# Modulation phase: conditioning vectors computed as rows per vector, with weight loads split by vector and columns made by transposes

A Trainium2 kernel in raw Bass, reviewed for correctness before it was run.

## The reference

~~~python
import numpy as np
import jax
import jax.numpy as jnp
def _softmax(x, axis=-1):
    return jax.nn.softmax(x, axis=axis)
def _gelu(x):
    return jax.nn.gelu(x, approximate=True)
def _silu(x):
    return jax.nn.silu(x)
def _sigmoid(x):
    return jax.nn.sigmoid(x)
def _layernorm(x, axis=-1, eps=1e-05):
    m = jnp.mean(x, axis=axis, keepdims=True)
    v = jnp.var(x, axis=axis, keepdims=True)
    return (x - m) / jnp.sqrt(v + eps)
def _scatter_add(tgt, idx, src, axis=0):
    return tgt.at[idx].add(src)
def _segment_sum(src, seg, n):
    return jax.ops.segment_sum(src, seg, n)
kernel_name = 'mk_cond_seq_d1_seqx_r2_a3c5b6'
def setup_inputs(seed: int=0):
    np.random.seed(seed)
    _w = jnp.asarray
    def _rec_inputs():
        import jax
        import jax.numpy as jnp
        _rk = jax.random.key(seed)
        x = -0.0003482 + 1 * jax.random.normal(jax.random.fold_in(_rk, 1), (2, 2048, 576), jnp.float32)
        _lenS = 2048 - jax.random.randint(jax.random.fold_in(_rk, 7), (2,), 0, max(1, 2048 // 4) + 1, jnp.int32)
        _lenS2 = 2048 - jax.random.randint(jax.random.fold_in(_rk, 8), (2,), 0, max(1, 2048 // 4) + 1, jnp.int32)
        cond_1152 = 0.00257642 + 1.0011 * jax.random.normal(jax.random.fold_in(_rk, 11), (2, 576), jnp.float32)
        return (x, cond_1152)
    x, cond_1152 = _rec_inputs()
    def _L0_cond_setup():
        import jax, jax.numpy as jnp
        import numpy as np
        H = 576
        NH = 16
        HD = H // NH
        MLP = int(H * 4.0)
        EPS = 1e-06
        def _ln(z, scale=None):
            m = jnp.mean(z, axis=-1, keepdims=True)
            v = jnp.mean(jnp.square(z - m), axis=-1, keepdims=True)
            y = (z - m) * jax.lax.rsqrt(v + EPS)
            if scale is not None:
                y = y * scale
            return y
        key = jax.random.key(seed)
        ks = jax.random.split(key, 16)
        B, N = (16, 512)
        x = jax.random.normal(ks[0], (B, N, H), dtype=jnp.float32)
        c = jax.random.normal(ks[1], (B, H), dtype=jnp.float32)
        def xav(k, fan_in, fan_out):
            lim = np.sqrt(6.0 / (fan_in + fan_out))
            return jax.random.uniform(k, (fan_in, fan_out), jnp.float32, -lim, lim)
        w_mod = 0.02 * jax.random.normal(ks[2], (H, 6 * H), dtype=jnp.float32)
        b_mod = 0.02 * jax.random.normal(ks[3], (6 * H,), dtype=jnp.float32)
        w_qkv = xav(ks[4], H, 3 * H)
        b_qkv = jnp.zeros((3 * H,), jnp.float32)
        g_q = jnp.ones((HD,), jnp.float32)
        g_k = jnp.ones((HD,), jnp.float32)
        w_proj = xav(ks[5], H, H)
        b_proj = jnp.zeros((H,), jnp.float32)
        w1 = xav(ks[6], H, MLP)
        b1 = jnp.zeros((MLP,), jnp.float32)
        w2 = xav(ks[7], MLP, H)
        b2 = jnp.zeros((H,), jnp.float32)
        return dict(x=x, c=c, w_mod=w_mod, b_mod=b_mod, w_qkv=w_qkv, b_qkv=b_qkv, g_q=g_q, g_k=g_k, w_proj=w_proj, b_proj=b_proj, w1=w1, b1=b1, w2=w2, b2=b2)
    _L0_cond_all = _L0_cond_setup()
    _L0_cond_in = {k: v for k, v in _L0_cond_all.items() if k in ('w_mod', 'b_mod', 'w_qkv', 'b_qkv', 'g_q', 'g_k', 'w_proj', 'b_proj', 'w1', 'b1', 'w2', 'b2')}
    del _L0_cond_all
    return {'x': x, 'cond_1152': cond_1152, 'L0_cond_w_mod': _L0_cond_in['w_mod'], 'L0_cond_b_mod': _L0_cond_in['b_mod'], 'L0_cond_w_qkv': _L0_cond_in['w_qkv'], 'L0_cond_b_qkv': _L0_cond_in['b_qkv'], 'L0_cond_g_q': _L0_cond_in['g_q'], 'L0_cond_g_k': _L0_cond_in['g_k'], 'L0_cond_w_proj': _L0_cond_in['w_proj'], 'L0_cond_b_proj': _L0_cond_in['b_proj'], 'L0_cond_w1': _L0_cond_in['w1'], 'L0_cond_b1': _L0_cond_in['b1'], 'L0_cond_w2': _L0_cond_in['w2'], 'L0_cond_b2': _L0_cond_in['b2']}
def reference(x, cond_1152, L0_cond_w_mod, L0_cond_b_mod, L0_cond_w_qkv, L0_cond_b_qkv, L0_cond_g_q, L0_cond_g_k, L0_cond_w_proj, L0_cond_b_proj, L0_cond_w1, L0_cond_b1, L0_cond_w2, L0_cond_b2):
    import jax
    import jax.numpy as jnp
    def _L0_cond_ref(x, c, w_mod, b_mod, w_qkv, b_qkv, g_q, g_k, w_proj, b_proj, w1, b1, w2, b2):
        import jax, jax.numpy as jnp
        import numpy as np
        H = 576
        NH = 16
        HD = H // NH
        MLP = int(H * 4.0)
        EPS = 1e-06
        def _ln(z, scale=None):
            m = jnp.mean(z, axis=-1, keepdims=True)
            v = jnp.mean(jnp.square(z - m), axis=-1, keepdims=True)
            y = (z - m) * jax.lax.rsqrt(v + EPS)
            if scale is not None:
                y = y * scale
            return y
        B, N, _ = x.shape
        mod = jax.nn.swish(c) @ w_mod + b_mod
        sh_msa, sc_msa, g_msa, sh_mlp, sc_mlp, g_mlp = jnp.split(mod, 6, axis=1)
        xn = _ln(x) * (1 + sc_msa[:, None, :]) + sh_msa[:, None, :]
        qkv = xn @ w_qkv + b_qkv
        qkv = qkv.reshape(B, N, 3, NH, HD).transpose(2, 0, 3, 1, 4)
        q, k, v = (qkv[0], qkv[1], qkv[2])
        q = _ln(q, g_q)
        k = _ln(k, g_k)
        attn = jax.nn.softmax(jnp.einsum('bhqd,bhkd->bhqk', q, k) * HD ** (-0.5), axis=-1)
        o = jnp.einsum('bhqk,bhkd->bhqd', attn, v)
        o = o.transpose(0, 2, 1, 3).reshape(B, N, H) @ w_proj + b_proj
        x = x + g_msa[:, None, :] * o
        xn2 = _ln(x) * (1 + sc_mlp[:, None, :]) + sh_mlp[:, None, :]
        h = jax.nn.gelu(xn2 @ w1 + b1, approximate=True)
        x = x + g_mlp[:, None, :] * (h @ w2 + b2)
        return x
    x = _L0_cond_ref(x, cond_1152, L0_cond_w_mod, L0_cond_b_mod, L0_cond_w_qkv, L0_cond_b_qkv, L0_cond_g_q, L0_cond_g_k, L0_cond_w_proj, L0_cond_b_proj, L0_cond_w1, L0_cond_b1, L0_cond_w2, L0_cond_b2)
    return x
_drawn_inputs = setup_inputs
def setup_inputs(seed=0):
    import zlib
    import numpy as np
    out = dict(_drawn_inputs(seed))
    spreads = {'L0_cond_b_qkv': (0.0, 0.33),
     'L0_cond_g_q': (1.0, 0.6),
     'L0_cond_g_k': (1.0, 0.6),
     'L0_cond_b_proj': (0.0, 0.289),
     'L0_cond_b1': (0.0, 0.361),
     'L0_cond_b2': (0.0, 0.329)}
    factors = {'L0_cond_b_mod': 4.309}
    for name, (base, spread) in spreads.items():
        noise = np.random.default_rng([zlib.crc32(name.encode()), seed]).standard_normal(out[name].shape)
        drawn = base * np.exp(spread * noise) if base else spread * noise
        out[name] = jnp.asarray(drawn.astype(out[name].dtype))
    for name, factor in factors.items():
        out[name] = (out[name] * factor).astype(out[name].dtype)
    return out
~~~

## The kernel before

This version passed the check below.

Parts that the change does not touch are left out, as marked.

~~~python
import concourse.bass as bass
import numpy as np
from concourse import mybir
from contextlib import ExitStack
F32 = mybir.dt.float32
F32R = mybir.dt.float32r
F16 = mybir.dt.float16
BF16 = mybir.dt.bfloat16
I32 = mybir.dt.int32
ALU = mybir.AluOpType
ACT = mybir.ActivationFunctionType
AX = mybir.AxisListType
B, N, H = 2, 2048, 576
NH = 16
HD = H // NH
MLP = 4 * H
EPS = 1e-6
P = 128
KF = H // P
KT = H - KF * P
KC = KF + 1
CH = 512
TPC = CH // P
NCH = N // CH
NT = N // P
GH = 4
NG = NH // GH
GW = GH * HD
QK = 2 * GH
VW = 2 * HD + 1
VP = VW + 1
RW = HD + 1
RP = RW + 1
SW = 3 * HD + 1
SP = 112
FT = MLP // P
HALF = H // 2
WS = 64.0
STEPS = NT // 2
UNITS = GH * NCH
LAG = 3
NP = 4
SAFE = 64.0
def bcast(ap, axis, n):
    v = ap.unsqueeze(axis)
    shape = list(v.shape)
    shape[axis] = n
    return v.broadcast_to(shape)
class Cut:
    def __init__(self, w, bias, out, cols, thirds=False):
        self.w, self.bias, self.out, self.cols, self.thirds = w, bias, out, cols, thirds
    def part(self, p0, p1, slot, c0):
# ... lines 53 to 58 left out
class Cutter:
    PIECE = KC * H
    STAGE = PIECE + 2 * H
    def __init__(self, nc, ctx, tag, stage, mats, w2=None, w2s=None):
        sem = lambda n: ctx.enter_context(nc.semaphore(tag + n))
# ... lines 64 to 71 left out
        self.landed = [sem(f"landed{i}") for i in range(2)]
        self.high, self.low, self.blank = sem("high"), sem("low"), sem("blank")
    def staged(self, s):
        return self.stage[:, s, 0:self.PIECE].rearrange("p (k n) -> p k n", k=KC)
# ... lines 76 to 80 left out
    def loads(self, n):
        if n >= len(self.pieces):
            return 1
        return 3 if self.pieces[n][0].bias is None else 5
    def load(self, sp, n):
        s = n % 2
# ... lines 87 to 94 left out
        sp.dma_start(self.staged(s)[:, 0:KF, :], m.w[0:KF * P, c0:c0 + H].rearrange("(k p) n -> p k n", p=P)).then_inc(self.landed[s], 16)
        for half in range(2):
            sp.dma_start(self.staged(s)[half * KT:(half + 1) * KT, KF, :], m.w[KF * P:H, c0:c0 + H]).then_inc(self.landed[s], 16)
        if m.bias is not None:
            for row in (64, 96):
# ... lines 100 to 102 left out
    def cut_high(self, act, n):
        self.wait_landed(act, n)
        if n >= len(self.pieces):
            _, _, words, high, _ = self.lot(n)
            act.activation(high, words, ACT.Copy, scale=WS).then_inc(self.high, 1)
            return
        (m, c0), s = self.pieces[n], n % 2
        x = self.staged(s)
        for k in range(KF):
            act.activation(m.part(0, P, k, c0), m.grouped(x[:, k, :]), ACT.Copy, scale=WS)
        act.activation(m.part(0, KT, 8, c0), m.grouped(x[0:KT, KF, :]), ACT.Copy, scale=WS)
        if m.bias is not None:
            act.wait_ge(self.blank, 1)
            act.activation(m.part(0, KT, 9, c0), m.grouped(x[0:KT, KF, :]), ACT.Copy, scale=WS)
            act.activation(m.part(64, 65, 9, c0), m.grouped(self.biases[64:65, s, :]), ACT.Copy, scale=WS)
            act.activation(self.bias_hi[96:97, s, :], self.biases[96:97, s, :], ACT.Copy, scale=WS)
        act.activation(self.tails[KT:P, s, :], x[KT:P, KF, :], ACT.Copy, scale=WS).then_inc(self.high, 1)
    def clear(self):
        for m in self.mats:
            if m.bias is not None:
                self.nc.vector.memset(m.out[64:P, 9, :], 0.0).then_inc(self.blank, 1)
    def cut_low(self, dve, n):
        def lower(out, src, hi):
            return self.nc.vector.scalar_tensor_tensor(out=out, in0=src, scalar=WS, in1=hi, op0=ALU.mult, op1=ALU.subtract)
        self.wait_landed(dve, n)
        dve.wait_ge(self.high, n + 1)
        if n >= len(self.pieces):
            _, _, words, high, low = self.lot(n)
            lower(low, words, high).then_inc(self.low, 1)
            return
        (m, c0), s = self.pieces[n], n % 2
        x = self.staged(s)
        for k in range(KF):
            lower(m.part(0, P, KF + k, c0), m.grouped(x[:, k, :]), m.part(0, P, k, c0))
        last = lower(m.part(KT, P, 8, c0), m.grouped(x[KT:P, KF, :]), m.grouped(self.tails[KT:P, s, :]))
        if m.bias is not None:
            last = lower(m.part(96, 97, 9, c0), m.grouped(self.biases[96:97, s, :]), m.grouped(self.bias_hi[96:97, s, :]))
        last.then_inc(self.low, 1)
def modulation(nc, keep, c, w_mod, b_mod, g_q, g_k, b2, gates_dram, w_qkv):
    with ExitStack() as ctx:
        sb = lambda n, s, d: ctx.enter_context(nc.sbuf_tensor(n, s, d))
        sem = lambda n: ctx.enter_context(nc.semaphore(n))
        wm = sb("wm", [P, KC, 6 * H], F32)
        cT = sb("cT", [P, KC, B], F32)
        sT = sb("sT", [P, KC, B], F32)
        eT = sb("eT", [P, KC, B], F32)
        rT = sb("rT", [P, KC, B], F32)
        bcol = sb("bcol", [P, 4, KC], F32)
        gates = sb("gates", [B, 3, H], F32)
        grow = sb("grow", [B, 2, H], F32)
        b2row = sb("b2row", [B, H], F32)
        gain2 = sb("gain2", [P, 2, HD], F32)
        bound = sb("bound", [P, 2], F32)
        pcol = ctx.enter_context(nc.psum_tensor("pcol", [P, 512], F32))
        prow = ctx.enter_context(nc.psum_tensor("prow", [P, 4, 512], F32))
        cutter = Cutter(nc, ctx, "q_", sb("stage", [P, 2, Cutter.STAGE], F32), [w_qkv])
        c_loaded, w_loaded, small_loaded = sem("c_loaded"), sem("wm_loaded"), sem("small_loaded")
        zeroed, exp_ready, silu_step, silu_ready = sem("zeroed"), sem("silu_exp"), sem("silu_step"), sem("silu_ready")
        cols_ready, rows_ready, rows_taken = sem("cols_ready"), sem("rows_ready"), sem("rows_taken")
        col_step, gain_step = sem("col_step"), sem("gain_step")
        ident_zero, gates_ready, gates_stored = sem("ident_zero"), sem("gates_ready"), sem("gates_stored")
        VECS = (0, 1, 3, 4)
        block = ctx.enter_context(nc.Block())
        @block.sync
        def _(sp):
            with nc.allow_non_contiguous_dma(reason="two short vectors"):
                for b in range(B):
                    sp.dma_start(cT[:, 0:KF, b], c[b, 0:KF * P].rearrange("(k p) -> p k", p=P)).then_inc(c_loaded, 16)
                    sp.dma_start(cT[0:KT, KF, b:b + 1], c[b, KF * P:H].rearrange("(p k) -> p k", k=1)).then_inc(c_loaded, 16)
            for k in range(KC):
                rows = P if k < KF else KT
                sp.dma_start(wm[0:rows, k, :], w_mod[k * P:k * P + rows, :]).then_inc(w_loaded, 16)
            for n in range(cutter.count):
                cutter.load(sp, n)
            sp.wait_ge(gates_ready, 2)
            sp.dma_start(gates_dram.rearrange("(b n) -> b n", b=B), gates[:, :, :].rearrange("b v n -> b (v n)")).then_inc(gates_stored, 16)
            sp.wait_ge(gates_stored, 16)
        @block.scalar
        def _(act):
            with nc.allow_non_contiguous_dma(reason="short vectors"):
                for n, vec in enumerate(VECS):
                    v = b_mod[vec * H:(vec + 1) * H]
                    act.dma_start(bcol[:, n, 0:KF], v[0:KF * P].rearrange("(k p) -> p k", p=P)).then_inc(small_loaded, 16)
                    for half in range(2):
                        act.dma_start(bcol[half * KT:(half + 1) * KT, n, KF:KC], v[KF * P:H].rearrange("(p k) -> p k", k=1)).then_inc(small_loaded, 16)
            for n, vec in enumerate((2, 5)):
                act.dma_start(grow[:, n, :], bcast(b_mod[vec * H:(vec + 1) * H], 0, B)).then_inc(small_loaded, 16)
            act.dma_start(b2row[:, :], bcast(b2, 0, B)).then_inc(small_loaded, 16)
            act.dma_start(gain2[:, 0, :], bcast(g_q, 0, P)).then_inc(small_loaded, 16)
            act.dma_start(gain2[:, 1, :], bcast(g_k, 0, P)).then_inc(small_loaded, 16)
            act.wait_ge(zeroed, 1)
            act.wait_ge(c_loaded, 16 * 2 * B)
            act.activation(eT[:, :, :], cT[:, :, :], ACT.Exp, scale=-1.0).then_inc(exp_ready, 1)
            for n in range(cutter.count):
                cutter.cut_high(act, n)
        @block.gpsimd
        def _(pool):
            pool.memset(keep.ident[:, :], 0.0).then_inc(ident_zero, 1)
            pool.memset(keep.ident16[:, :], 0.0).then_inc(ident_zero, 1)
            pool.memset(keep.fold[:, :], 0.0).then_inc(ident_zero, 1)
            pool.memset(keep.power[:, :], -0.5)
            pool.memset(keep.eps[:, :], EPS)
            pool.memset(keep.head_eps[:, :], HD * EPS * WS * WS)
            pool.memset(keep.ones16[:, :], 1.0)
            pool.wait_ge(ident_zero, 3)
            for m in (keep.ident, keep.ident16):
                pool.affine_select(out=m[:, :], in_=m[:, :], compare_op=ALU.not_equal, fill=1.0,
                                   base=0, pattern=[[-1, P]], channel_multiplier=1)
            pool.affine_select(out=keep.fold[:, :], in_=keep.fold[:, :], compare_op=ALU.not_equal, fill=1.0,
                               base=0, pattern=[[-1, RP]], channel_multiplier=1).then_inc(ident_zero, 1)
            pool.wait_ge(ident_zero, 4)
            pool.affine_select(out=keep.fold[:, 0:HD], in_=keep.fold[:, 0:HD], compare_op=ALU.not_equal, fill=1.0,
                               base=-RW, pattern=[[-1, HD]], channel_multiplier=1)
        @block.vector
        def _(dve):
            nc.vector.memset(cT[KT:P, KF, :], 0.0).then_inc(zeroed, 1)
            dve.wait_ge(exp_ready, 1)
            nc.vector.tensor_scalar_add(rT[:, :, :], eT[:, :, :], 1.0).then_inc(silu_step, 1)
            dve.wait_ge(silu_step, 1)
            nc.vector.reciprocal(eT[:, :, :], rT[:, :, :]).then_inc(silu_step, 1)
            dve.wait_ge(silu_step, 2)
            nc.vector.tensor_tensor(sT[:, :, :], cT[:, :, :], eT[:, :, :], ALU.mult).then_inc(silu_ready, 1)
            cutter.clear()
            dve.wait_ge(small_loaded, 16 * 17)
            nc.vector.scalar_tensor_tensor(out=keep.gain[:, :], in0=gain2[:, 0, :], scalar=HD ** -0.5,
                                           in1=gain2[:, 1, :], op0=ALU.mult, op1=ALU.mult).then_inc(gain_step, 1)
            dve.wait_ge(gain_step, 1)
            nc.vector.tensor_reduce(bound[:, 0:1], keep.gain[:, :], AX.X, ALU.max,
                                    apply_absolute_value=True).then_inc(gain_step, 1)
            dve.wait_ge(gain_step, 2)
            nc.vector.tensor_scalar(bound[:, 1:2], bound[:, 0:1], float(HD), SAFE, ALU.mult, ALU.is_gt).then_inc(gain_step, 1)
            dve.wait_ge(gain_step, 3)
            nc.vector.tensor_copy(keep.unsafe[:, :], bound[:, 1:2])
            for n in range(cutter.count):
                cutter.cut_low(dve, n)
            dve.wait_ge(cols_ready, 1)
            for b in range(B):
                nc.vector.tensor_tensor(keep.cols[:, b, :, :], pcol[:, 0:4 * KC * B].rearrange("p (v k b) -> p b v k", v=4, b=B)[:, b, :, :],
                                        bcol[:, :, :], ALU.add).then_inc(col_step, 1)
            dve.wait_ge(col_step, B)
            for v in (1, 3):
                nc.vector.tensor_scalar_add(keep.cols[:, :, v, :], keep.cols[:, :, v, :], 1.0)
            for v in range(2):
                dve.wait_ge(rows_ready, v + 1)
                nc.vector.tensor_tensor(gates[:, v, :].rearrange("p (h n) -> p h n", h=2), prow[0:B, v * 2:v * 2 + 2, 0:HALF],
                                        grow[:, v, :].rearrange("p (h n) -> p h n", h=2), ALU.add).then_inc(rows_taken, 1)
                dve.wait_ge(rows_taken, v + 1)
                if v == 1:
                    nc.vector.tensor_tensor(gates[:, 2, :], gates[:, v, :], b2row[:, :], ALU.mult).then_inc(gain_step, 1)
                    dve.wait_ge(gain_step, 4)
                nc.vector.tensor_scalar_mul(gates[:, v, :], gates[:, v, :], 1.0 / WS).then_inc(gates_ready, 1)
        @block.tensor
        def _(pe):
            pe.wait_ge(silu_ready, 1)
            pe.wait_ge(w_loaded, 16 * KC)
            for n, vec in enumerate(VECS):
                for m in range(KC + 1):
                    f, rows, at = min(m, KF), P if m < KF else KT, KT if m == KC else 0
                    for k in range(KC):
                        kr = P if k < KF else KT
                        last = nc.tensor.matmul(pcol[at:at + rows, (n * KC + f) * B:(n * KC + f + 1) * B],
                                                wm[0:kr, k, vec * H + f * P:vec * H + f * P + rows], sT[0:kr, k, :],
                                                start=(k == 0), stop=(k == KC - 1))
            last.then_inc(cols_ready, 1)
            for n, vec in enumerate((2, 5)):
                for half in range(2):
                    for k in range(KC):
                        kr = P if k < KF else KT
                        last = nc.tensor.matmul(prow[0:B, n * 2 + half, 0:HALF], sT[0:kr, k, :],
                                                wm[0:kr, k, vec * H + half * HALF:vec * H + (half + 1) * HALF],
                                                start=(k == 0), stop=(k == KC - 1))
                last.then_inc(rows_ready, 1)
def split_products(xhi, xlo, w, tokens, cols, bias=True):
    for k in range(KF):
        yield xhi[:, k, tokens], w[:, k, cols]
        yield xhi[:, k, tokens], w[:, KF + k, cols]
        yield xlo[:, k, tokens], w[:, k, cols]
    yield xhi[:, KF, tokens], w[:, 8, cols]
    if bias:
        yield xlo[0:97, KF, tokens], w[0:97, 9, cols]
    else:
        yield xlo[0:KT, KF, tokens], w[0:KT, 8, cols]
def attention(nc, keep, x, o_dram, wq):
    with ExitStack() as ctx:
        sb = lambda n, s, d: ctx.enter_context(nc.sbuf_tensor("at_" + n, s, d))
        sem = lambda n: ctx.enter_context(nc.semaphore("at_" + n))
        xf = x.rearrange("b n h -> (b n) h")
        stats = sb("stats", [P, TPC, 2, 6], F32)
        mv = sb("mv", [P, TPC, 2], F32)
        rstd = sb("rstd", [P, 2, TPC], F32)
        xhi = sb("xhi", [P, KC, N], F16)
        xlo = sb("xlo", [P, KC, N], F16)
        total = sb("total", [P, TPC * QK], F32)
        ssq = sb("ssq", [P, 2, TPC * QK], F32)
        qkT = sb("qkT", [SP, 2 * QK, N], F16)
        v32 = sb("v32", [P, 2 * NT, GH, HD], F32)
        v16 = sb("v16", [P, 2, NT, VP], F16)
        vr = sb("vr", [P, 2, NT, RP], F32R)
        traw = sb("traw", [P, QK, HD], F32)
        txc = sb("txc", [P, QK, HD], F32)
        ttotal = sb("ttotal", [P, QK], F32)
        diag = txc[:, :, :].rearrange("p e d -> p (e d)").bitcast(F16)[:, 0:P]
        tssq = sb("tssq", [P, 2, QK], F32)
        tstk = sb("tstk", [P, QK, SP], F16)
        oT = sb("oT", [VW, CH], F32)
        rden = sb("rden", [P, TPC], F32)
        og = sb("og", [P, NT, HD], F32)
        pgate = keep.gate[:, 20:24]
        nmax = sb("nmax", [P, 2], F32)
        def overlaid(*sets):
            size = lambda tensors: sum(-(-int(np.prod(shape[1:])) * (2 if d == F16 else 4) // 32) * 32 for _, shape, d in tensors)
            pad = max(map(size, sets)) - size(sets[-1])
            if pad:
                sets = (*sets[:-1], [*sets[-1], (sets[-1][0][0] + "_pad", [P, pad // 4], F32)])
            made = []
            for n, tensors in enumerate(sets):
                with ExitStack() as one:
                    place = ctx if n == len(sets) - 1 else one
                    made += [place.enter_context(nc.sbuf_tensor("at_" + name, shape, d)) for name, shape, d in tensors]
            return made
# ... lines 323 to 330 left out
        ps = ctx.enter_context(nc.psum_tensor("at_ps", [P, 8, 512], F32))
        mm_bank = lambda i: ps[:, i, :]
        tq_bank = lambda i: ps[:, 4 + i, :].bitcast(F16)
        acc = ps[:, 4:6, :].rearrange("p a n -> p (a n)")
        fold_bank = ps[:, 6, :]
        tile_bank = ps[:, 7, :]
        x_loaded = sem("x_loaded")
        stats_ready, mv_ready, var_ready, rstd_ready, y_ready = sem("stats"), sem("mv"), sem("var"), sem("rstd"), sem("y")
        xt_ready, aff_ready, xhi_ready, xlo_ready = sem("xt"), sem("aff"), sem("xhi"), sem("xlo")
        qkv_ready, raw_ready = sem("qkv"), sem("raw")
        v_ready, total_ready, xc_ready, sq_ready, ssq_ready, msq_ready, hrstd_ready = (
            sem("v"), sem("total"), sem("xc"), sem("sq"), sem("ssq"), sem("msq"), sem("hrstd"))
        yn_ready, yg_ready, high_ready, low_ready = sem("yn"), sem("yg"), sem("high"), sem("low")
        tq_ready, tq_act, tq_dve, fixed = sem("tq"), sem("tq_act"), sem("tq_dve"), sem("fixed")
        scores_ready, exp_done, plo_ready, pv_done = sem("scores"), sem("exp"), sem("plo"), sem("pv")
        oT_ready, fold_ready, rden_ready, o_ready, o_stored = sem("oT"), sem("foldr"), sem("rden"), sem("o"), sem("o_stored")
        t_mm, t_raw, t_total, t_xc, t_sq, t_ssq, t_msq, t_rstd, t_yn, t_yg, t_high, t_low, t_tq, t_evac = (
            sem("t_" + n) for n in ("mm", "raw", "total", "xc", "sq", "ssq", "msq", "rstd", "yn", "yg", "high", "low", "tq", "evac"))
        vh_ready, head_ready = sem("vh"), sem("head")
        g_scores, g_max, g_diag, g_row, g_done = sem("g_scores"), sem("g_max"), sem("g_diag"), sem("g_row"), sem("g_done")
        block = ctx.enter_context(nc.Block())
        @block.sync
        def _(sp):
            with sp.Fori(0, B) as b:
                with sp.Fori(0, NCH) as j:
                    J = b * NCH + j
# ... lines 357 to 366 left out
        def _(pool):
# ... lines 368 to 377 left out
            with pool.Fori(0, B) as b:
                with pool.Fori(0, NCH) as j:
                    J = b * NCH + j
                    pool.wait_ge(mv_ready, J + 1)
                    pool.tensor_tensor(rstd[:, 0, :], mv[:, :, 1], keep.eps[:, 0:TPC], ALU.add).then_inc(var_ready, 1)
                    pool.wait_ge(var_ready, J + 1)
                    pool.tensor_tensor(rstd[:, 1, :], rstd[:, 0, :], keep.power[:, 0:TPC], ALU.pow).then_inc(rstd_ready, 1)
                with pool.Fori(0, NCH) as j:
                    C = b * NCH + j
                    pool.wait_ge(ssq_ready, C + 1)
                    pool.tensor_tensor(ssq[:, 1, :], ssq[:, 0, :], keep.head_eps[:, :], ALU.add).then_inc(msq_ready, 1)
                    pool.wait_ge(msq_ready, C + 1)
                    pool.tensor_tensor(ssq[:, 1, :], ssq[:, 1, :], keep.power[:, 0:TPC * QK], ALU.pow).then_inc(hrstd_ready, 1)
# ... lines 391 to 393 left out
                with pool.Fori(0, NG - 1) as g:
                    it = b * NG + g
                    for h in range(GH):
                        for qc in range(NCH):
                            X = (b * (NG - 1) + g) * NT + h * NCH + qc
                            pool.wait_ge(t_ssq, X + 2)
                            pool.tensor_tensor(tssq[:, 1, :], tssq[:, 0, :], keep.head_eps[:, 0:QK], ALU.add).then_inc(t_msq, 1)
                            pool.wait_ge(t_msq, X + 1)
                            pool.tensor_tensor(tssq[:, 1, :], tssq[:, 1, :], keep.power[:, 0:QK], ALU.pow).then_inc(t_rstd, 1)
# ... lines 403 to 410 left out
        def _(act):
# ... lines 412 to 429 left out
            def exps(unit, u, first=False, cut=None):
                for s in range(STEPS):
# ... lines 432 to 434 left out
                    act.wait_ge(scores_ready, n + 1)
                    act.wait_ge(pv_done, n + 1 - NP + 1 if not first or s >= NP else unit * STEPS + 1)
                    act.activation(p[:, s % NP, :], ps[:, 2 * (s % 2):2 * (s % 2) + 2, :].rearrange("p a n -> p (a n)"),
                                   ACT.Exp).then_inc(exp_done, 1)
# ... lines 439 to 456 left out
            with act.Fori(0, B) as b:
                with act.Fori(0, NCH) as j:
                    J = b * NCH + j
                    for k in range(KC):
                        n = J * KC + k
                        act.wait_ge(xt_ready, n + 1)
                        act.wait_ge(xlo_ready, n + (0 if k else 1))
                        act.activation(aff[:, k % 2, :], ps[:, 4 + k % 2, :], ACT.Identity,
                                       bias=keep.cols[:, bass.ds(b, 1), 0, k:k + 1].rearrange("p b k -> p (b k)"),
                                       scale=keep.cols[:, bass.ds(b, 1), 1, k:k + 1].rearrange("p b k -> p (b k)")).then_inc(aff_ready, 1)
                        act.wait_ge(aff_ready, n + 2)
                        act.copy(xhi[:, k, bass.ds(j * CH, CH)], aff[:, k % 2, :]).then_inc(xhi_ready, 1)
                act.wait_ge(pv_done, b * NG * UNITS * STEPS + 1)
                for j in range(NCH + 1):
                    C = b * NCH + j
                    if j < NCH:
# ... lines 473 to 478 left out
                        act.activation(v32[:, j * TPC:(j + 1) * TPC, :, :].rearrange("p i h d -> p i (h d)"), raw[:, :, 2 * GW:3 * GW],
                                       ACT.Copy, scale=1.0 / WS).then_inc(v_ready, 1)
                    for jt in ([j - 2] if j >= 2 else []) + ([j - 1] if j == NCH else []):
                        for i in range(2):
# ... lines 483 to 495 left out
                def group(g, part, cut):
                    it = b * NG + g
                    X = (b * (NG - 1) + g) * NT
# ... lines 499 to 511 left out
        def _(dve):
            def low_parts(unit, u, first=False, cut=None):
                for s in range(STEPS):
                    n, X = unit * STEPS + s, cut
                    if cut is not None and s == 3:
                        dve.wait_ge(t_raw, X + 1)
                        nc.vector.tensor_reduce(ttotal[:, :], traw[:, :, :], AX.X, ALU.add).then_inc(t_total, 1)
                    if cut is not None and s == 7:
                        dve.wait_ge(t_rstd, X + 1)
                        nc.vector.scalar_tensor_tensor(out=txc[:, :, :], in0=txc[:, :, :], scalar=HD ** 0.5, in1=bcast(tssq[:, 1, :], 2, HD),
                                                       op0=ALU.mult, op1=ALU.mult).then_inc(t_yn, 1)
                    dve.wait_ge(exp_done, n + 3)
                    high = p[:, s % NP, :].bitcast(BF16).rearrange("p (n t) -> p n t", t=2)[:, :, 1]
# ... lines 525 to 531 left out
                    if s == 3:
                        dve.wait_ge(t_total, X + 1)
                        dve.wait_ge(t_high, 2 * X + 1)
                        nc.vector.scalar_tensor_tensor(out=txc[:, :, :], in0=bcast(ttotal[:, :], 2, HD), scalar=-1.0 / HD, in1=traw[:, :, :],
                                                       op0=ALU.mult, op1=ALU.add).then_inc(t_xc, 1)
                    if s == 5:
                        dve.wait_ge(t_sq, X + 1)
                        nc.vector.tensor_reduce(tssq[:, 0, :], traw[:, :, :], AX.X, ALU.add).then_inc(t_ssq, 1)
                    if s == 7:
                        dve.wait_ge(t_yn, X + 1)
                        nc.vector.tensor_tensor(txc[:, 0:GH, :], txc[:, 0:GH, :], bcast(keep.gain[:, :], 1, GH), ALU.mult).then_inc(t_yg, 1)
            def tile_low(X):
                dve.wait_ge(t_high, 2 * X)
# ... lines 545 to 547 left out
            def finish(done, u):
# ... lines 549 to 553 left out
                nc.vector.tensor_tensor(og[:, bass.ds((u % NCH) * TPC, TPC), :], out[:, :, 0:HD],
                                        bcast(rden[:, :], 2, HD), ALU.mult).then_inc(o_ready, 1)
            nc.vector.memset(xlo[64:P, KF, :], 1.0)
            nc.vector.memset(v16[:, :, :, HD:HD + 1], 1.0)
# ... lines 558 to 565 left out
            with dve.Fori(0, B) as b:
# ... lines 567 to 587 left out
                def low_x(J, j):
                    for k in range(KC):
                        rows = P if k < KF else KT
                        dve.wait_ge(xhi_ready, J * KC + k + 1)
                        nc.vector.tensor_tensor(xlo[0:rows, k, bass.ds(j * CH, CH)], aff[0:rows, k % 2, :],
                                                xhi[0:rows, k, bass.ds(j * CH, CH)], ALU.subtract).then_inc(xlo_ready, 1)
                stats_of(b * NCH, 0)
                normalise(b * NCH, 0)
                with dve.Fori(0, NCH - 1) as j:
                    J = b * NCH + j
# ... lines 598 to 604 left out
                for j in range(NCH + 1):
                    C = b * NCH + j
                    if j < NCH:
                        dve.wait_ge(raw_ready, 2 * C + 2)
                        qk = raw[:, :, 0:2 * GW].rearrange("p i (e d) -> p i e d", e=QK)
                        nc.vector.tensor_reduce(total[:, :], qk, AX.X, ALU.add).then_inc(total_ready, 1)
                        dve.wait_ge(total_ready, C + 1)
                        for i in range(TPC):
# ... lines 613 to 621 left out
                    if j < NCH:
                        dve.wait_ge(sq_ready, C + 1)
                        nc.vector.tensor_reduce(ssq[:, 0, :], sq[:, :, :, :], AX.X, ALU.add).then_inc(ssq_ready, 1)
                        dve.wait_ge(hrstd_ready, C + 1)
                        heads = xc[:, :, :, :].rearrange("p i e d -> p (i e) d")
                        nc.vector.scalar_tensor_tensor(out=heads, in0=heads, scalar=HD ** 0.5, in1=bcast(ssq[:, 1, :], 2, HD),
                                                       op0=ALU.mult, op1=ALU.mult).then_inc(yn_ready, 1)
                        dve.wait_ge(yn_ready, C + 1)
                        nc.vector.tensor_tensor(xc[:, :, 0:GH, :], xc[:, :, 0:GH, :], bcast(bcast(keep.gain[:, :], 1, GH), 1, TPC),
                                                ALU.mult).then_inc(yg_ready, 1)
                        part = stk[:, j % 2, :, :, :]
                        dve.wait_ge(high_ready, 2 * C + 1)
# ... lines 634 to 638 left out
                def group(g, part, cut):
                    it = b * NG + g
                    X = (b * (NG - 1) + g) * NT
                    with dve.If(dve_unsafe > 0):
                        with dve.Fori(0, GH * NT) as n:
# ... lines 644 to 647 left out
                            dve.wait_ge(g_max, G + 2)
                            nc.vector.tensor_scalar(diag[:, :], keep.ident16[:, :], nmax[:, 0:1], None, ALU.mult).then_inc(g_diag, 1)
                            dve.wait_ge(g_row, G + 1)
                            nc.vector.tensor_copy(qkT[0:1, bass.ds(part * QK + h, 1), bass.ds(i * P, P)].rearrange("p a n -> p (a n)"),
# ... lines 652 to 663 left out
        def _(pe):
# ... lines 665 to 707 left out
            def transposes(b, j):
                for i in range(TPC):
                    C = b * NCH + j
# ... lines 711 to 722 left out
            with pe.Fori(0, B) as b:
                with pe.Fori(0, NCH) as j:
                    J = b * NCH + j
                    pe.wait_ge(y_ready, J + 3)
                    for k in range(KC):
                        pe.wait_ge(aff_ready, J * KC + k + (0 if k else 1))
                        for i in range(TPC):
                            last = nc.tensor.transpose(ps[:, 4 + k % 2, i * P:(i + 1) * P], y[:, i, k * P:(k + 1) * P], keep.ident[:, :])
                        last.then_inc(xt_ready, 1)
                for j in range(NCH):
                    C = b * NCH + j
# ... lines 734 to 750 left out
                def group(g, part, cut):
# ... lines 752 to 758 left out
                    with pe.If(pe_unsafe > 0):
                        with pe.Fori(0, GH * NT) as n:
# ... lines 761 to 768 left out
                            pe.wait_ge(g_diag, G + 1)
                            nc.tensor.matmul(ps[0:1, 4, 0:P], keep.ones16[:, 0:1], diag[:, :], start=True, stop=True).then_inc(g_row, 1)
                        pe.wait_ge(g_done, (it + 1) * GH * NT)
                        pe.nop()
# ... lines 773 to 805 left out
def mlp(nc, keep, x, o_dram, out, w_proj, b_proj, w1_in, b1, w2, gates_dram):
    with ExitStack() as ctx:
        sb = lambda n, s, d: ctx.enter_context(nc.sbuf_tensor("ml_" + n, s, d))
        sem = lambda n: ctx.enter_context(nc.semaphore("ml_" + n))
# ... lines 810 to 833 left out
        ps = ctx.enter_context(nc.psum_tensor("ml_ps", [P, 8, 512], F32))
# ... lines 835 to 844 left out
        CHUNKS = B * NCH
        EARLY = W1_CUT
# ... lines 847 to 849 left out
        def _(sp):
# ... lines 851 to 866 left out
            load(0, first=True, weights=True)
            sp.dma_start(gates[:, :, :, :].rearrange("p b v n -> p (b v n)"), bcast(gates_dram, 0, P)).then_inc(gates_loaded, 16)
            with nc.allow_non_contiguous_dma(reason="a short vector"):
                sp.dma_start(b1col[:, :], b1.rearrange("(f p) -> p f", p=P)).then_inc(b1_loaded, 16)
# ... lines 871 to 878 left out
        def _(pool):
            pool.wait_ge(gates_loaded, 16)
            with pool.Fori(0, CHUNKS) as J:
                pool.wait_ge(mv_ready, J + 1)
                pool.tensor_tensor(rstd[:, 0, :], mv[:, :, 1], keep.eps[:, 0:TPC], ALU.add).then_inc(var_ready, 1)
                pool.wait_ge(var_ready, J + 1)
                pool.tensor_tensor(rstd[:, 1, :], rstd[:, 0, :], keep.power[:, 0:TPC], ALU.pow).then_inc(rstd_ready, 1)
# ... lines 886 to 891 left out
        def _(act):
# ... lines 893 to 896 left out
            def affine(J):
                for k in range(KC):
                    n = J * KC + k
                    act.wait_ge(xt_ready, n + 1)
                    act.wait_ge(xlo_ready, n + (0 if k else 1))
                    b = J // NCH
                    col = lambda v: keep.cols[:, bass.ds(b, 1), v, k:k + 1].rearrange("p b k -> p (b k)")
# ... lines 904 to 906 left out
            def gelus(J, f0, f1):
                for f in range(f0, f1):
# ... lines 909 to 911 left out
                    act.activation(g32[:, f % 2, :], up_bank(f), ACT.Gelu_apprx_tanh, bias=b1col[:, f:f + 1],
                                   scale=1.0 / WS).then_inc(gelu_done, 1)
            cutter.cut_high(act, 0)
            high_o(0)
# ... lines 916 to 928 left out
        def _(dve):
            def low_o(J):
                for k in range(KC):
                    rows = P if k < KF else KT
                    dve.wait_ge(ohi_ready, J * KC + k + 1)
                    nc.vector.tensor_tensor(olo[0:rows, k, :], tr_bank(k)[0:rows, :], ohi[0:rows, k, :], ALU.subtract).then_inc(olo_ready, 1)
            def residual(J, i, r, v, after):
                row = x1[:, bass.ds((J % 2) * TPC + i, 1), :].rearrange("p a n -> p (a n)")
                dve.wait_ge(pair_ready, r + 1)
                gate = gates[:, bass.ds(J // NCH, 1), v, :].rearrange("p a (h n) -> p (a h) n", h=2)
                nc.vector.tensor_tensor(part[:, i % 2, :].rearrange("p (h n) -> p h n", h=2), pair(i), gate, ALU.mult).then_inc(pair_taken, 1)
                dve.wait_ge(pair_taken, r + 1)
                nc.vector.tensor_tensor(row, row, part[:, i % 2, :], ALU.add).then_inc(after, 1)
            def project(J, r0):
                dve.wait_ge(x_loaded, 16 * (J + 1))
# ... lines 944 to 963 left out
            def low_x(J):
                for k in range(KC):
                    rows = P if k < KF else KT
                    dve.wait_ge(xhi_ready, J * KC + k + 1)
                    nc.vector.tensor_tensor(xlo[0:rows, k, :], aff[0:rows, k % 2, :], xhi[0:rows, k, :], ALU.subtract).then_inc(xlo_ready, 1)
            def hidden(J, f0, f1):
                for f in range(f0, f1):
# ... lines 971 to 1069 left out
class Keep:
    def __init__(self, ctx, nc):
        sb = lambda n, s, d: ctx.enter_context(nc.sbuf_tensor(n, s, d))
# ... lines 1073 to 1083 left out
def dit_block(nc, x, c, w_mod, b_mod, w_qkv, b_qkv, g_q, g_k, w_proj, b_proj, w1, b1, w2, b2, out, o_dram, gates_dram):
    o_flat = o_dram.rearrange("b n h -> (b n) h")
    with ExitStack() as ctx:
        keep = Keep(ctx, nc)
        with nc.sbuf_tensor("wq", [P, 10, 3 * H], F16) as wq:
# ... lines 1089 to 1091 left out
_INS = ["x", "cond_1152"] + ["L0_cond_" + n for n in
        ("w_mod", "b_mod", "w_qkv", "b_qkv", "g_q", "g_k", "w_proj", "b_proj", "w1", "b1", "w2", "b2")]
def kernel(**inputs):
# ... lines 1095 to 1099 left out
    for name in _INS:
        a = _np.ascontiguousarray(inputs[name])
        arrays[f"in_{name}"] = a
        args.append(nc.dram_tensor(f"in_{name}", a.shape, mybir.dt.from_np(a.dtype), kind="ExternalInput").ap())
    out = nc.dram_tensor("out_0", (B, N, H), F32, kind="ExternalOutput").ap()
    o_dram = nc.dram_tensor("attention_out", (B, N, H), F32, kind="Internal").ap()
    gates_dram = nc.dram_tensor("gates_row", (B * 3 * H,), F32, kind="Internal").ap()
# ... lines 1107 to 1109 left out
~~~

## The change

The modulation product is computed in row form for all six vectors. The conditioning vector is the stationary operand, and each matmul streams 288 weight columns instead of producing two output columns at a time. The weights are loaded vector by vector in the order of use, so that TensorE can start on the first vector while later ones arrive, with two PSUM bank pairs used in turn. The four shift and scale vectors get bias and +1 in row form and are turned into per-partition columns by small transposes. The many short bias DMAs become one broadcast load.

~~~diff
--- before.py
+++ after.py
@@ -146,48 +146,43 @@
         cT = sb("cT", [P, KC, B], F32)
         sT = sb("sT", [P, KC, B], F32)
         eT = sb("eT", [P, KC, B], F32)
         rT = sb("rT", [P, KC, B], F32)
-        bcol = sb("bcol", [P, 4, KC], F32)
+        rows = sb("rows", [B, 4, KC * P], F32)
         gates = sb("gates", [B, 3, H], F32)
-        grow = sb("grow", [B, 2, H], F32)
+        brow = sb("brow", [B, 6, H], F32)
         b2row = sb("b2row", [B, H], F32)
         gain2 = sb("gain2", [P, 2, HD], F32)
         bound = sb("bound", [P, 2], F32)
         pcol = ctx.enter_context(nc.psum_tensor("pcol", [P, 512], F32))
         prow = ctx.enter_context(nc.psum_tensor("prow", [P, 4, 512], F32))
+        pair = lambda n: prow[0:B, 2 * (n % 2):2 * (n % 2) + 2, 0:HALF]
         cutter = Cutter(nc, ctx, "q_", sb("stage", [P, 2, Cutter.STAGE], F32), [w_qkv])
         c_loaded, w_loaded, small_loaded = sem("c_loaded"), sem("wm_loaded"), sem("small_loaded")
         zeroed, exp_ready, silu_step, silu_ready = sem("zeroed"), sem("silu_exp"), sem("silu_step"), sem("silu_ready")
         cols_ready, rows_ready, rows_taken = sem("cols_ready"), sem("rows_ready"), sem("rows_taken")
-        col_step, gain_step = sem("col_step"), sem("gain_step")
+        row_step, turn_ready, gain_step, ident_done = sem("row_step"), sem("turn_ready"), sem("gain_step"), sem("ident_done")
         ident_zero, gates_ready, gates_stored = sem("ident_zero"), sem("gates_ready"), sem("gates_stored")
-        VECS = (0, 1, 3, 4)
+        VECS = (0, 1, 3, 4, 2, 5)
         block = ctx.enter_context(nc.Block())
         @block.sync
         def _(sp):
             with nc.allow_non_contiguous_dma(reason="two short vectors"):
                 for b in range(B):
                     sp.dma_start(cT[:, 0:KF, b], c[b, 0:KF * P].rearrange("(k p) -> p k", p=P)).then_inc(c_loaded, 16)
                     sp.dma_start(cT[0:KT, KF, b:b + 1], c[b, KF * P:H].rearrange("(p k) -> p k", k=1)).then_inc(c_loaded, 16)
-            for k in range(KC):
-                rows = P if k < KF else KT
-                sp.dma_start(wm[0:rows, k, :], w_mod[k * P:k * P + rows, :]).then_inc(w_loaded, 16)
+            for vec in VECS:
+                cols = slice(vec * H, (vec + 1) * H)
+                sp.dma_start(wm[:, 0:KF, cols], w_mod[0:KF * P, cols].rearrange("(k p) n -> p k n", p=P)).then_inc(w_loaded, 16)
+                sp.dma_start(wm[0:KT, KF, cols], w_mod[KF * P:H, cols]).then_inc(w_loaded, 16)
             for n in range(cutter.count):
                 cutter.load(sp, n)
             sp.wait_ge(gates_ready, 2)
             sp.dma_start(gates_dram.rearrange("(b n) -> b n", b=B), gates[:, :, :].rearrange("b v n -> b (v n)")).then_inc(gates_stored, 16)
             sp.wait_ge(gates_stored, 16)
         @block.scalar
         def _(act):
-            with nc.allow_non_contiguous_dma(reason="short vectors"):
-                for n, vec in enumerate(VECS):
-                    v = b_mod[vec * H:(vec + 1) * H]
-                    act.dma_start(bcol[:, n, 0:KF], v[0:KF * P].rearrange("(k p) -> p k", p=P)).then_inc(small_loaded, 16)
-                    for half in range(2):
-                        act.dma_start(bcol[half * KT:(half + 1) * KT, n, KF:KC], v[KF * P:H].rearrange("(p k) -> p k", k=1)).then_inc(small_loaded, 16)
-            for n, vec in enumerate((2, 5)):
-                act.dma_start(grow[:, n, :], bcast(b_mod[vec * H:(vec + 1) * H], 0, B)).then_inc(small_loaded, 16)
+            act.dma_start(brow[:, :, :].rearrange("b v n -> b (v n)"), bcast(b_mod, 0, B)).then_inc(small_loaded, 16)
             act.dma_start(b2row[:, :], bcast(b2, 0, B)).then_inc(small_loaded, 16)
             act.dma_start(gain2[:, 0, :], bcast(g_q, 0, P)).then_inc(small_loaded, 16)
             act.dma_start(gain2[:, 1, :], bcast(g_k, 0, P)).then_inc(small_loaded, 16)
             act.wait_ge(zeroed, 1)
@@ -205,10 +200,11 @@
             pool.memset(keep.head_eps[:, :], HD * EPS * WS * WS)
             pool.memset(keep.ones16[:, :], 1.0)
             pool.wait_ge(ident_zero, 3)
             for m in (keep.ident, keep.ident16):
-                pool.affine_select(out=m[:, :], in_=m[:, :], compare_op=ALU.not_equal, fill=1.0,
-                                   base=0, pattern=[[-1, P]], channel_multiplier=1)
+                last = pool.affine_select(out=m[:, :], in_=m[:, :], compare_op=ALU.not_equal, fill=1.0,
+                                          base=0, pattern=[[-1, P]], channel_multiplier=1)
+            last.then_inc(ident_done, 1)
             pool.affine_select(out=keep.fold[:, :], in_=keep.fold[:, :], compare_op=ALU.not_equal, fill=1.0,
                                base=0, pattern=[[-1, RP]], channel_multiplier=1).then_inc(ident_zero, 1)
             pool.wait_ge(ident_zero, 4)
             pool.affine_select(out=keep.fold[:, 0:HD], in_=keep.fold[:, 0:HD], compare_op=ALU.not_equal, fill=1.0,
@@ -222,9 +218,9 @@
             nc.vector.reciprocal(eT[:, :, :], rT[:, :, :]).then_inc(silu_step, 1)
             dve.wait_ge(silu_step, 2)
             nc.vector.tensor_tensor(sT[:, :, :], cT[:, :, :], eT[:, :, :], ALU.mult).then_inc(silu_ready, 1)
             cutter.clear()
-            dve.wait_ge(small_loaded, 16 * 17)
+            dve.wait_ge(small_loaded, 16 * 4)
             nc.vector.scalar_tensor_tensor(out=keep.gain[:, :], in0=gain2[:, 0, :], scalar=HD ** -0.5,
                                            in1=gain2[:, 1, :], op0=ALU.mult, op1=ALU.mult).then_inc(gain_step, 1)
             dve.wait_ge(gain_step, 1)
             nc.vector.tensor_reduce(bound[:, 0:1], keep.gain[:, :], AX.X, ALU.max,
@@ -234,45 +230,47 @@
             dve.wait_ge(gain_step, 3)
             nc.vector.tensor_copy(keep.unsafe[:, :], bound[:, 1:2])
             for n in range(cutter.count):
                 cutter.cut_low(dve, n)
+            for n, vec in enumerate(VECS):
+                dve.wait_ge(rows_ready, n + 1)
+                out = rows[:, n, 0:H] if n < 4 else gates[:, n - 4, :]
+                nc.vector.tensor_tensor(out.rearrange("b (h n) -> b h n", h=2), pair(n),
+                                        brow[:, vec, :].rearrange("b (h n) -> b h n", h=2), ALU.add).then_inc(rows_taken, 1)
+                dve.wait_ge(rows_taken, n + 1)
+                if n in (1, 3):
+                    nc.vector.tensor_scalar_add(rows[:, n, 0:H], rows[:, n, 0:H], 1.0).then_inc(row_step, 1)
+                    dve.wait_ge(row_step, n // 2 + 1)
+                if n < 4:
+                    nc.vector.tensor_copy(rows[:, n, H:KC * P], rows[:, n, KF * P:H]).then_inc(turn_ready, 1)
+                    continue
+                if n == 5:
+                    nc.vector.tensor_tensor(gates[:, 2, :], gates[:, 1, :], b2row[:, :], ALU.mult).then_inc(gain_step, 1)
+                    dve.wait_ge(gain_step, 4)
+                nc.vector.tensor_scalar_mul(gates[:, n - 4, :], gates[:, n - 4, :], 1.0 / WS).then_inc(gates_ready, 1)
             dve.wait_ge(cols_ready, 1)
-            for b in range(B):
-                nc.vector.tensor_tensor(keep.cols[:, b, :, :], pcol[:, 0:4 * KC * B].rearrange("p (v k b) -> p b v k", v=4, b=B)[:, b, :, :],
-                                        bcol[:, :, :], ALU.add).then_inc(col_step, 1)
-            dve.wait_ge(col_step, B)
-            for v in (1, 3):
-                nc.vector.tensor_scalar_add(keep.cols[:, :, v, :], keep.cols[:, :, v, :], 1.0)
-            for v in range(2):
-                dve.wait_ge(rows_ready, v + 1)
-                nc.vector.tensor_tensor(gates[:, v, :].rearrange("p (h n) -> p h n", h=2), prow[0:B, v * 2:v * 2 + 2, 0:HALF],
-                                        grow[:, v, :].rearrange("p (h n) -> p h n", h=2), ALU.add).then_inc(rows_taken, 1)
-                dve.wait_ge(rows_taken, v + 1)
-                if v == 1:
-                    nc.vector.tensor_tensor(gates[:, 2, :], gates[:, v, :], b2row[:, :], ALU.mult).then_inc(gain_step, 1)
-                    dve.wait_ge(gain_step, 4)
-                nc.vector.tensor_scalar_mul(gates[:, v, :], gates[:, v, :], 1.0 / WS).then_inc(gates_ready, 1)
+            nc.vector.tensor_copy(keep.cols[:, :, :, :].rearrange("p b v k -> p v k b"),
+                                  pcol[:, 0:4 * KC * B].rearrange("p (v k b) -> p v k b", v=4, b=B))
         @block.tensor
         def _(pe):
             pe.wait_ge(silu_ready, 1)
-            pe.wait_ge(w_loaded, 16 * KC)
             for n, vec in enumerate(VECS):
-                for m in range(KC + 1):
-                    f, rows, at = min(m, KF), P if m < KF else KT, KT if m == KC else 0
-                    for k in range(KC):
-                        kr = P if k < KF else KT
-                        last = nc.tensor.matmul(pcol[at:at + rows, (n * KC + f) * B:(n * KC + f + 1) * B],
-                                                wm[0:kr, k, vec * H + f * P:vec * H + f * P + rows], sT[0:kr, k, :],
-                                                start=(k == 0), stop=(k == KC - 1))
-            last.then_inc(cols_ready, 1)
-            for n, vec in enumerate((2, 5)):
+                pe.wait_ge(w_loaded, 32 * (n + 1))
+                if n >= 2:
+                    pe.wait_ge(rows_taken, n - 1)
                 for half in range(2):
                     for k in range(KC):
                         kr = P if k < KF else KT
-                        last = nc.tensor.matmul(prow[0:B, n * 2 + half, 0:HALF], sT[0:kr, k, :],
+                        last = nc.tensor.matmul(pair(n)[:, half, :], sT[0:kr, k, :],
                                                 wm[0:kr, k, vec * H + half * HALF:vec * H + (half + 1) * HALF],
                                                 start=(k == 0), stop=(k == KC - 1))
                 last.then_inc(rows_ready, 1)
+            pe.wait_ge(ident_done, 1)
+            pe.wait_ge(turn_ready, 4)
+            for n in range(4):
+                for k in range(KC):
+                    last = nc.tensor.transpose(pcol[:, (n * KC + k) * B:(n * KC + k + 1) * B], rows[:, n, k * P:(k + 1) * P], keep.ident[0:B, 0:B])
+            last.then_inc(cols_ready, 1)
 def split_products(xhi, xlo, w, tokens, cols, bias=True):
     for k in range(KF):
         yield xhi[:, k, tokens], w[:, k, cols]
         yield xhi[:, k, tokens], w[:, KF + k, cols]
~~~

## The check

The check is the build for the chip, then a run in the instruction-level simulator with its race detector on. The run must end, and the outputs must be finite and agree with the reference within bounds. The ways it can end:

A. it passes
B. a data race: two accesses to the same memory (SBUF, PSUM or DRAM) that nothing orders, a PSUM bank conflict among them
C. a semaphore race: a wait that different increments can meet, or an increment or clear that is not ordered with a wait and can change what the wait sees
D. deadlock or hang: instructions wait on each other for ever, whether the build finds the cycle, the simulator stops, or the run times out
E. NaN or inf turns up in an output or on the way
F. wrong values: finite, but they differ from the reference by more than the check allows
G. a read of memory that was never written or still holds another tile's data, or an access out of bounds
H. the build refuses the kernel: no space, an operand or instruction that the hardware rules do not allow, or a check of the builder such as low-precision accumulation
I. the chip stops the program with an error

## The review, before the run

**Weight loads against matmuls (`w_loaded`), the riskiest place.** The old code issued five DMAs on `w_loaded` and waited once for the total, `16 * KC`. The new loop issues two DMAs for each of six vectors. SP does not wait between them, so twelve DMAs, worth 192, can be in flight on one semaphore.

PE now waits at intermediate values: `pe.wait_ge(w_loaded, 32 * (n + 1))`, that is 32, 64, 96, 128, 160 and 192. Only 192 names a unique set of increments. The value 32 is meant to mean the two DMAs of vector 0. Increments from vector 1 or later can supply part of it.

The Trainium skill's DMA page says a DMA's 16 comes from separate engines finishing independently, and that completion is not FIFO per issuing queue. It also says two in-flight DMAs sharing a semaphore can satisfy an earlier wait. Here a fast engine may have posted for three DMAs while a slow one has posted once, and the sum still reaches 32. The matmul would then read `wm[0:kr, k, vec * H + ...]` before it has landed. No later wait protects vectors 0 and 1.

Elsewhere the visible code avoids this. `c_loaded` and `small_loaded` are waited on at their totals. The cutter keeps `landed0` and `landed1` apart for its two slots. Only a detector that treats one queue's DMAs as completing in order would accept the new waits.

**PSUM row pairs.** `pair(n)` alternates between banks 0–1 and 2–3 of `prow`. For n ≥ 2, PE waits `rows_taken` ≥ n-1, which is the DVE read of pair n-2. DVE waits `rows_ready` ≥ n+1, raised by the last matmul of the second half. Each half has its own bank and its own `start`. Safe.

**Row buffer.** `rows` is [2, 4, 640]. Columns 0:576 come from the add, and 576:640 are copied from 512:576. That reproduces the old duplicated tail on partitions 64–127, so no column stays unwritten. The in-place +1 waits on `rows_taken`, and the copy waits on `row_step` at n//2+1, which gives 1 and 2. PE waits `turn_ready` ≥ 4 against exactly four copies. Safe.

**Identity.** `ident_done` is raised only by the `ident16` select, while PE reads `keep.ident`. This needs in-order completion on Pool. ACT already relies on the same pattern, where one increment covers a run of activations in `cut_high`. Probably safe.

**Transposes.** Input is [2, 128], identity [2, 2], output [128, 2], all fp32. Forty columns fit in the single `pcol` bank, and nothing accumulates across them. DVE reads after `cols_ready`. The layout (v k b) matches the copy into `keep.cols`. Safe.

**Gates.** n = 4 and 5 map to gates 0 and 1. `gain_step` reaches 3 earlier and 4 at the b2 product. The product is waited on before gate 1 is scaled in place. `gates_ready` reaches 2. Safe.

**Small loads.** Four DMAs remain, and the wait is `16 * 4`. The broadcast of `b_mod` has shape [2, 3456], matching the flattened `brow`. Safe.

**Deadlock.** DVE finishes `cut_low` without needing PE. PE stalls at n = 2 until DVE reaches the row loop. SP waits on `gates_ready` only after all its loads are issued. No cycle.

**Space and names.** `rows` and `brow` add about 19 KB net per partition. With `wm` at 69 KB, `stage` at 32 KB and `wq` at 35 KB, the phase stays near 170 KB plus small constants. PSUM uses five banks. The old loop variable `rows` is gone from these blocks, so nothing shadows the tensor.

**Numerics.** The products and bias adds are the same fp32 ones, with +1 in the same order. VECS (0, 1, 3, 4) puts the scale vectors at rows 1 and 3.

The place that deserves the least trust is the ladder of partial waits on `w_loaded`.

A 21%, B 10%, C 62%, D 1%, E 1%, F 1%, G 1%, H 2%, I 1%

Forecast: C

## The result

The version failed with a semaphore race.

~~~text
SemaphoreRace: PE (I-230) waits for semaphore $106 wm_loaded >= 32, which can be met by SP (I-56) (incremented it to 16), SP (I-57) (incremented it to 32) and also by SP (I-66) (incremented it to 176), SP (I-67) (incremented it to 192): on hardware the wait may pass after either.
~~~

## The repair

A later version passed the same check. Against the failing version:

~~~diff
--- before.py
+++ after.py
@@ -151,35 +151,35 @@
         gates = sb("gates", [B, 3, H], F32)
         brow = sb("brow", [B, 6, H], F32)
         b2row = sb("b2row", [B, H], F32)
         gain2 = sb("gain2", [P, 2, HD], F32)
         bound = sb("bound", [P, 2], F32)
         pcol = ctx.enter_context(nc.psum_tensor("pcol", [P, 512], F32))
         prow = ctx.enter_context(nc.psum_tensor("prow", [P, 4, 512], F32))
         pair = lambda n: prow[0:B, 2 * (n % 2):2 * (n % 2) + 2, 0:HALF]
         cutter = Cutter(nc, ctx, "q_", sb("stage", [P, 2, Cutter.STAGE], F32), [w_qkv])
-        c_loaded, w_loaded, small_loaded = sem("c_loaded"), sem("wm_loaded"), sem("small_loaded")
+        c_loaded, w_loaded, small_loaded = sem("c_loaded"), [sem(f"wm_loaded{n}") for n in range(6)], sem("small_loaded")
         zeroed, exp_ready, silu_step, silu_ready = sem("zeroed"), sem("silu_exp"), sem("silu_step"), sem("silu_ready")
         cols_ready, rows_ready, rows_taken = sem("cols_ready"), sem("rows_ready"), sem("rows_taken")
         row_step, turn_ready, gain_step, ident_done = sem("row_step"), sem("turn_ready"), sem("gain_step"), sem("ident_done")
         ident_zero, gates_ready, gates_stored = sem("ident_zero"), sem("gates_ready"), sem("gates_stored")
         VECS = (0, 1, 3, 4, 2, 5)
         block = ctx.enter_context(nc.Block())
         @block.sync
         def _(sp):
             with nc.allow_non_contiguous_dma(reason="two short vectors"):
                 for b in range(B):
                     sp.dma_start(cT[:, 0:KF, b], c[b, 0:KF * P].rearrange("(k p) -> p k", p=P)).then_inc(c_loaded, 16)
                     sp.dma_start(cT[0:KT, KF, b:b + 1], c[b, KF * P:H].rearrange("(p k) -> p k", k=1)).then_inc(c_loaded, 16)
-            for vec in VECS:
+            for n, vec in enumerate(VECS):
                 cols = slice(vec * H, (vec + 1) * H)
-                sp.dma_start(wm[:, 0:KF, cols], w_mod[0:KF * P, cols].rearrange("(k p) n -> p k n", p=P)).then_inc(w_loaded, 16)
-                sp.dma_start(wm[0:KT, KF, cols], w_mod[KF * P:H, cols]).then_inc(w_loaded, 16)
+                sp.dma_start(wm[:, 0:KF, cols], w_mod[0:KF * P, cols].rearrange("(k p) n -> p k n", p=P)).then_inc(w_loaded[n], 16)
+                sp.dma_start(wm[0:KT, KF, cols], w_mod[KF * P:H, cols]).then_inc(w_loaded[n], 16)
             for n in range(cutter.count):
                 cutter.load(sp, n)
             sp.wait_ge(gates_ready, 2)
             sp.dma_start(gates_dram.rearrange("(b n) -> b n", b=B), gates[:, :, :].rearrange("b v n -> b (v n)")).then_inc(gates_stored, 16)
             sp.wait_ge(gates_stored, 16)
         @block.scalar
         def _(act):
             act.dma_start(brow[:, :, :].rearrange("b v n -> b (v n)"), bcast(b_mod, 0, B)).then_inc(small_loaded, 16)
             act.dma_start(b2row[:, :], bcast(b2, 0, B)).then_inc(small_loaded, 16)
@@ -223,20 +223,18 @@
             nc.vector.scalar_tensor_tensor(out=keep.gain[:, :], in0=gain2[:, 0, :], scalar=HD ** -0.5,
                                            in1=gain2[:, 1, :], op0=ALU.mult, op1=ALU.mult).then_inc(gain_step, 1)
             dve.wait_ge(gain_step, 1)
             nc.vector.tensor_reduce(bound[:, 0:1], keep.gain[:, :], AX.X, ALU.max,
                                     apply_absolute_value=True).then_inc(gain_step, 1)
             dve.wait_ge(gain_step, 2)
             nc.vector.tensor_scalar(bound[:, 1:2], bound[:, 0:1], float(HD), SAFE, ALU.mult, ALU.is_gt).then_inc(gain_step, 1)
             dve.wait_ge(gain_step, 3)
             nc.vector.tensor_copy(keep.unsafe[:, :], bound[:, 1:2])
-            for n in range(cutter.count):
-                cutter.cut_low(dve, n)
             for n, vec in enumerate(VECS):
                 dve.wait_ge(rows_ready, n + 1)
                 out = rows[:, n, 0:H] if n < 4 else gates[:, n - 4, :]
                 nc.vector.tensor_tensor(out.rearrange("b (h n) -> b h n", h=2), pair(n),
                                         brow[:, vec, :].rearrange("b (h n) -> b h n", h=2), ALU.add).then_inc(rows_taken, 1)
                 dve.wait_ge(rows_taken, n + 1)
                 if n in (1, 3):
                     nc.vector.tensor_scalar_add(rows[:, n, 0:H], rows[:, n, 0:H], 1.0).then_inc(row_step, 1)
                     dve.wait_ge(row_step, n // 2 + 1)
@@ -244,23 +242,25 @@
                     nc.vector.tensor_copy(rows[:, n, H:KC * P], rows[:, n, KF * P:H]).then_inc(turn_ready, 1)
                     continue
                 if n == 5:
                     nc.vector.tensor_tensor(gates[:, 2, :], gates[:, 1, :], b2row[:, :], ALU.mult).then_inc(gain_step, 1)
                     dve.wait_ge(gain_step, 4)
                 nc.vector.tensor_scalar_mul(gates[:, n - 4, :], gates[:, n - 4, :], 1.0 / WS).then_inc(gates_ready, 1)
             dve.wait_ge(cols_ready, 1)
             nc.vector.tensor_copy(keep.cols[:, :, :, :].rearrange("p b v k -> p v k b"),
                                   pcol[:, 0:4 * KC * B].rearrange("p (v k b) -> p v k b", v=4, b=B))
+            for n in range(cutter.count):
+                cutter.cut_low(dve, n)
         @block.tensor
         def _(pe):
             pe.wait_ge(silu_ready, 1)
             for n, vec in enumerate(VECS):
-                pe.wait_ge(w_loaded, 32 * (n + 1))
+                pe.wait_ge(w_loaded[n], 32)
                 if n >= 2:
                     pe.wait_ge(rows_taken, n - 1)
                 for half in range(2):
                     for k in range(KC):
                         kr = P if k < KF else KT
                         last = nc.tensor.matmul(pair(n)[:, half, :], sT[0:kr, k, :],
                                                 wm[0:kr, k, vec * H + half * HALF:vec * H + (half + 1) * HALF],
                                                 start=(k == 0), stop=(k == KC - 1))
                 last.then_inc(rows_ready, 1)
~~~

## Which parts matter

Each of these was run through the same check:

- only the part of the repair at lines 232 to 233 (from `for n in range(cutter.count):`) of the failing version: failed with a semaphore race, as before
- only the part of the repair at lines 253 to 253 (from `@block.tensor`) of the failing version: failed with a semaphore race, as before
- the repair without its part at lines 232 to 233 (from `for n in range(cutter.count):`) of the failing version: gave wrong values ("output 0 (2, 2048, 576): relative error 2.169e-02 (under 2e-2 is asked for); farthest at (1, 614, 391): 0.9729450941085815 for 1.2838819026947021")
- the repair without its part at lines 253 to 253 (from `@block.tensor`) of the failing version: deadlocked ("DeadlockException: Deadlock detected! / simulate(): machine quiescent with 14 timeline(s) still parked — deadlock: /   core 0 I-119: parked on SemWait { wait: SyncWait { sync_type: semaphore, id: 100, ant_name: Some("q_landed0"), wait_mode: sem_ge_imm, wait_value: Some(160), wait_reg: None }, receive_overhead_ns: 8 }")

## Why

The fault is in two places that work together. On SP, the loop `for vec in VECS:` issues two DMAs per vector, each with `.then_inc(w_loaded, 16)`, and never waits between them. On PE, `pe.wait_ge(w_loaded, 32 * (n + 1))` waits on that same semaphore at 32, 64, 96, 128, 160 and 192.

Six vectors times two DMAs is twelve increments of 16, or 192 in all. In issue order they are I-56 to I-67. I-56 and I-57 belong to vector 0 and would bring the count to 16 and 32. I-66 and I-67 belong to the sixth vector, n = 5, and would bring it to 176 and 192.

Nothing makes vector 0's DMAs complete first. A count of 32 can therefore be built from increments of later DMAs, which is the tool's complaint: I-56 and I-57 "and also by" I-66 and I-67. The first wait is the one reported. The waits for n = 1 and 2 have the same form. 192 is unambiguous, because it needs every increment.

The version before used one semaphore safely. It issued five DMAs and waited once for `16 * KC` = 80, the full total. Splitting the wait to overlap loads with matmuls removed that property.

The cure is `w_loaded` as `[sem(f"wm_loaded{n}") for n in range(6)]`, with `enumerate(VECS)` on SP, `.then_inc(w_loaded[n], 16)` on both DMAs, and `pe.wait_ge(w_loaded[n], 32)`. Each semaphore now receives exactly 32, so the wait needs both DMAs of its own vector. This orders the data and does not merely quiet the checker. The overlap is kept.

The repair also moves the `cutter.cut_low(dve, n)` loop from before the row loop to after the column copy. The runs show that neither half of the move alone removes the race (the whole move without the semaphore lines was not run):

- Only the removal, or only the insertion: semaphore race as before.
- The rest of the repair without the removal: no race report, but wrong values, relative error 2.169e-02. The loop then runs twice.
- The rest without the insertion: no race report, but a deadlock. The loop then runs nowhere.

So the two halves of the move belong together, and the failures without one half come from the half-made move.

For the wrong values, the likely path is that the second pass of `cut_low` finds its waits already met and reads a stage slot (`s = n % 2`) that a later piece has overwritten.

For the deadlock, SP's third `cutter.load` comes first in code order and ACT's third `cutter.cut_high` follows it. The parked wait is q_landed0 at 160, which is two pieces of five loads at 16, so it fits ACT waiting for the second piece in slot 0. SP would be holding that load back until `low` rises, which in the printed code only `cut_low` does. Part of the cutter is left out, and the message names no engine, so both paths are inferred.

The evidence does not settle whether the semaphore lines alone, with `cut_low` left where it was, would pass. That would be a smaller repair, and it was not run. It also does not show why the tool names the last pair and not those between.

## On a chip

Yes, it can do harm on a chip. The Trainium skill's DMA page says each of up to 16 engines posts its own increment, that completion is not FIFO per issuing engine, and that on trn2 a wait shared by two DMAs in flight was seen to pass while data was still stale. Here PE could multiply with parts of `wm` that had not landed and give wrong modulation vectors; no chip run of this kernel is shown.

## The review in hindsight

The review forecast C, and the tool reported C on the semaphore that it had ranked first.

The deciding step was to compare each wait value with the total in flight: twelve DMAs worth 192, waits at 32 to 192, and "Only 192 names a unique set of increments." Contrasting this with the old single wait at `16 * KC` showed what the change had given up. It also separated the new waits from `c_loaded` and `small_loaded`, which are waited on at their totals.

It kept 21% for a pass, on the idea that a detector might treat one queue's DMAs as completing in order. The run shows that this detector does not.

The places it closed as safe, such as the PSUM pairs, the row tail and the transposes, are unchanged in the version that passed. No real flaw shows in the review.

## What to carry to other kernels

When one wait for all loads is split into waits for parts, compare each wait value with the total of increments that can be in flight on that semaphore. When the DMAs are issued with no wait between them, a DMA wait below that total does not say which transfers have landed, even when one queue issued them in order. Give each group that is waited on separately its own semaphore and wait for that group's full count. When a producer or consumer loop is moved, apply both halves: here a loop run twice gave wrong values, and a loop run nowhere gave a deadlock.
